# A change to a kernel

A Trainium2 kernel in raw Bass. Each change is traced through the code before it is run; then its result is given, and at the end why.

## The inputs

From the reference program:

~~~python
kernel_name = 'mk_gps_d2_gnn_r16_07cff4'
~~~

The reference program's inputs, by name, type and shape:

~~~text
x: float32 [3125, 256]
src: int32 [50000]
dst: int32 [50000]
L0_gnn_weight: float32 [256, 256]
L0_gnn_attn_l: float32 [4, 64]
L0_gnn_attn_r: float32 [4, 64]
L0_mix_w_qkv: float32 [768, 256, 5]
L0_mix_bn_gamma: float32 [768]
L0_mix_bn_beta: float32 [768]
L0_mix_w_dw: float32 [768, 1, 5]
L0_mix_w_pw: float32 [768, 32, 1]
L0_mix_w_res: float32 [256, 512, 1]
L0_mix_b_res: float32 [256]
L0_ffn_W_gat: float32 [256, 16]
L0_ffn_att_src: float32 [4, 4]
L0_ffn_att_dst: float32 [4, 4]
L0_ffn_b_gat: float32 [16]
L0_ffn_ln_gamma: float32 [16]
L0_ffn_ln_beta: float32 [16]
L0_ffn_W1: float32 [4, 256, 512]
L0_ffn_b1: float32 [4, 512]
L0_ffn_W2: float32 [4, 512, 256]
L0_ffn_b2: float32 [4, 256]
L0_ffn_edge_index: int32 [2, 65536]
L1_gnn_W_w: float32 [256, 256]
L1_gnn_W_b: float32 [256]
L1_gnn_a: float32 [256]
L1_mix_Wq: float32 [256, 256]
L1_mix_bq: float32 [256]
L1_mix_Wk: float32 [256, 256]
L1_mix_bk: float32 [256]
L1_mix_Wv: float32 [256, 256]
L1_mix_bv: float32 [256]
L1_mix_Wo: float32 [256, 256]
L1_mix_bo: float32 [256]
L1_mix_W1: float32 [256, 1024]
L1_mix_b1: float32 [1024]
L1_mix_W2: float32 [1024, 256]
L1_mix_b2: float32 [256]
L1_mix_ln1_g: float32 [256]
L1_mix_ln1_b: float32 [256]
L1_mix_ln2_g: float32 [256]
L1_mix_ln2_b: float32 [256]
L1_ffn_Wr: float32 [256, 8]
L1_ffn_W1s: float32 [256, 1024]
L1_ffn_b1s: float32 [1024]
L1_ffn_W2s: float32 [1024, 256]
L1_ffn_b2s: float32 [256]
L1_ffn_W1p: float32 [8, 256, 1024]
L1_ffn_b1p: float32 [8, 1024]
L1_ffn_W2p: float32 [8, 1024, 256]
L1_ffn_b2p: float32 [8, 256]
~~~

## The kernel

This version passes the check below. Parts that the changes do not touch are left out, as marked.

~~~python
import math
import numpy as np
import concourse.bass as bass
from concourse import mybir
from contextlib import ExitStack
FP32 = mybir.dt.float32
FP16 = mybir.dt.float16
BF16 = mybir.dt.bfloat16
I32 = mybir.dt.int32
ALU = mybir.AluOpType
ACT = mybir.ActivationFunctionType
AX = mybir.AxisListType
# ... lines 13 to 28 left out
BC = 16
class Net:
# ... lines 31 to 35 left out
    def sem(self, name):
        self.sems.append(self.nc.alloc_semaphore(name))
# ... lines 38 to 155 left out
def moments(dve, s3, mean, var, tmp, count):
# ... lines 157 to 162 left out
    dve.tensor_scalar(var, var, 1.0 / count, 1e-5, ALU.mult, ALU.add)
# ... lines 164 to 432 left out
class FirstMixer:
# ... lines 434 to 436 left out
    def __init__(self, m):
# ... lines 438 to 449 left out
        self.zeroed, self.w_ready, self.relued, self.z_made, self.z_kept, self.uv_root = (
            m.sem("a0_" + x) for x in ("zeroed", "w_ready", "relued", "z_made", "z_kept", "uv_root"))
# ... lines 452 to 474 left out
    def project(self, pe, g, j):
# ... lines 476 to 478 left out
        for b in range(3):
# ... lines 480 to 487 left out
            done.then_inc(self.z_made, 1)
    def keep_z(self, act, g, j):
        zj, U, zb = self.z[g % 2][:, j, :], self.U, self.zb
        for b in range(3):
            act.wait_ge(self.z_made, 3 * (g * self.G + j) + b + 1)
# ... lines 493 to 505 left out
def mix0_start(m, placing, mixer):
# ... lines 507 to 521 left out
    with nc.Block() as block:
# ... lines 523 to 609 left out
        def _(act):
# ... lines 611 to 617 left out
            def chunk(c):
# ... lines 619 to 621 left out
            for c in range(NCH + 1):
                chunk(c)
# ... lines 624 to 646 left out
def mix0_attention(m, routes, placing, mixer):
# ... lines 648 to 651 left out
    mixer.z.append(m.sb("a0_z1", [P, G * Z])[:, :].rearrange("p (g c) -> p g c", g=G))
# ... lines 653 to 816 left out
        self.tag, self.read, self.cols = tag, read, cols
# ... lines 818 to 912 left out
        cols, tag = ed.cols, ed.tag
        self.cols, self.nb = cols, cols // BC
# ... lines 915 to 1020 left out
        ed, cols = self.ed, self.cols
# ... lines 1022 to 1092 left out
        cols = self.cols
# ... lines 1094 to 1124 left out
        m, ed, cols = self.m, self.ed, self.cols
# ... lines 1126 to 1261 left out
class SortBeside(Sort):
# ... lines 1263 to 1268 left out
        cols, tag = ed.read, ed.tag
        self.cols, self.nb = ed.cols, cols // BC
# ... lines 1271 to 1316 left out
    def block_of(self, n):
        return divmod(n - self.rank_at, self.PACE)
# ... lines 1319 to 1344 left out
        ed, cols = self.ed, self.ed.read
# ... lines 1346 to 1422 left out
    def vector_slot(self, dve, n):
# ... lines 1424 to 1436 left out
        elif n >= self.rank_at:
# ... lines 1438 to 1459 left out
            elif self.move_at < n < self.end_at:
                t, h = divmod(n - self.move_at, 2)
# ... lines 1462 to 1466 left out
    def tensor_slot(self, pe, n):
# ... lines 1468 to 1481 left out
        elif n >= self.rank_at:
# ... lines 1483 to 1494 left out
            elif self.move_at <= n < self.end_at:
                self.tensor_half(pe, *divmod(n - self.move_at, 2))
# ... lines 1497 to 1504 left out
    def bank_free(self, pe, t, use):
        before, kind = divmod(t * self.USES + use - 2, self.USES)
# ... lines 1507 to 1548 left out
        m, cols = self.m, self.cols
# ... lines 1550 to 1570 left out
    def scalar_slot(self, act, n):
# ... lines 1572 to 1580 left out
        elif n >= self.rank_at:
# ... lines 1582 to 1592 left out
            elif n >= self.move_at:
                t, h = divmod(n - self.move_at, 2)
# ... lines 1595 to 1606 left out
class RowsByProducts:
    BLOCKS, GROUP = 5, 4
    def __init__(self, m, ed, G, W, first, saved, place):
# ... lines 1610 to 1618 left out
        self.part = [place(f"gp_part{i}", [128, NT * W]) for i in range(2)]
# ... lines 1620 to 1624 left out
    def use(self, n):
        g, kind = divmod(n - self.first, self.GROUP + 1)
# ... lines 1627 to 1635 left out
    def vector_thirds(self, dve):
        wide = lambda x: x[0:P, :].rearrange("p (w t) -> p t w", w=self.W)
        rest, whole = wide(self.part[0]), self.m.hg[:, :, 0:self.W]
# ... lines 1639 to 1649 left out
    def vector_take(self, dve, c):
        b, W = c // BC, self.W
        part = self.part[c % 2]
        dve.wait_ge(self.made, c + 1)
        by_word = lambda x: x.rearrange("p (w t) -> p w t", w=W)
        dve.tensor_tensor(by_word(part), by_word(self.bank[:, 0:NT * W]),
# ... lines 1656 to 1658 left out
        dve.tensor_reduce(self.G[:, self.lo + c, 0:W], by_word(part), AX.X, ALU.add)
# ... lines 1660 to 1742 left out
        H, cols = sp_.H, ed.cols
# ... lines 1744 to 1797 left out
        sp_, ed, cols, first = self.sp_, self.ed, self.ed.cols, self.first
# ... lines 1799 to 1818 left out
def join_nodes(m, tag, ed, sp_, H, F, GT, last, result, r_stored, add_nodes, own_e=None, early=None, late=None, then=None):
    nc, cols = m.nc, ed.cols
# ... lines 1821 to 1825 left out
    with Stage(m):
# ... lines 1827 to 1841 left out
        me, mc, mx, we, wc, ws, den, part = (m.sb(tag + x, [P, GT, H]) for x in (
# ... lines 1843 to 1848 left out
        with nc.Block() as block:
# ... lines 1850 to 1867 left out
            def _(dve):
# ... lines 1869 to 1914 left out
                for g in range(NG):
# ... lines 1916 to 1919 left out
                    for j in range(0, GT, per_bank):
# ... lines 1921 to 1926 left out
                        dve.tensor_copy(part[:, js, :], rc[:, :, HF:HF + H])
# ... lines 1928 to 1953 left out
                    dve.tensor_tensor(part[:, :, :], part[:, :, :], wc[:, :, :], ALU.mult)
                    dve.drain()
                    dve.tensor_tensor(den[:, :, :], den[:, :, :], part[:, :, :], ALU.add)
# ... lines 1957 to 1997 left out
                    bank, lo = in_bank(t)
                    if t >= 8 * per_bank:
                        pe.wait_ge(read, t - 8 * per_bank + 1)
                    pe.matmul(m.ps[bank][:P, lo:lo + W + 1], pick[:, t, :], row[:, :], start=True, stop=True
                              ).then_inc(carried, 1)
class GatNodes(NodeProduct):
    H, F = 4, 4
    AHEAD, LATE = 15, 16
    def __init__(self, m, hg, placing, spots, ex):
        self.placing, self.spots, self.ex = placing, spots, ex
        self.back = m.sb("gn_back", [128, COLS0])
        super().__init__(m, "gn", self.H * self.F + 2 * self.H)
        HF, H = self.H * self.F, self.H
        m.gat_src = m.dram("gat_src", [N, HF + H])
        self.hg = hg
        self.att = m.sb("gn_att", [128, 2, HF])
        self.prod = m.sb("gn_prod", [128, 2, K2, HF])
    def load(self, sp):
        io, HF = self.m.io, self.H * self.F
        self.loads(sp, self.w[:, :, 0:HF], io["L0_ffn_W_gat"].rearrange("(k p) d -> p k d", p=128))
        for i, name in enumerate(("L0_ffn_att_src", "L0_ffn_att_dst")):
            self.loads(sp, self.att[:, i, :], io[name].rearrange("h c -> (h c)").partition_broadcast(128))
        self.spots.bounds(sp)
        self.spots.clear(sp)
        self.ex.load(sp)
    def store(self, sp):
        m = self.m
        for t in range(0, NT, 5):
            ts = slice(t, t + 5)
            sp.wait_ge(self.kept, t + 5 + 4)
            self.stored.nodes(sp, m.gat_src.rearrange("(t p) c -> p t c", p=P)[:, ts, :], self.hg[:, ts, 0:20])
            self.stored.nodes(sp, m.gat_dst.rearrange("(t p) c -> p t c", p=P)[:, ts, :], self.hg[:, ts, 20:24])
            if t == 10:
                self.placing.load(sp, self.back[:, :])
        sp.wait_ge(self.stored.sem, self.stored.all)
    def after(self, dve):
        self.placing.add(dve, self.back[:, :])
    def beside(self, pool, normed):
        self.placing.send(pool, self.LATE)
        pool.wait_ge(self.spots.goal_ready, 1)
        pool.wait_ge(self.spots.cleared, 16)
        self.spots.place(pool, self.AHEAD, self.kept)
    def prepare(self, dve):
        w, H, HF = self.w, self.H, self.H * self.F
        self.spots.goals(dve)
        dve.wait_ge(self.loads.sem, 48)
        for i in range(2):
            for k in range(K2):
                dve.tensor_tensor(self.prod[:, i, k, :], w[:, k, 0:HF], self.att[:, i, :], ALU.mult)
        dve.drain()
        for i in range(2):
            for k in range(K2):
                dve.tensor_reduce(w[:, k, HF + H * i:HF + H * (i + 1)],
                                  self.prod[:, i, k, :].rearrange("p (h c) -> p h c", h=H), AX.X, ALU.add)
        dve.drain().then_inc(self.w_ready, 1)
    def rows(self, t):
        return self.hg[:, t, :]
def gat_edges(m, ed, ex, near, arena, next_edges, next_lists, placing):
    nc, io = m.nc, m.io
    H, F, cols = 4, 4, ed.cols
    HF, W = H * F, H * F + 2 * H
    nb = cols // BC
    m.agg0 = m.sb("agg0", [P, NT, HF])
    m.gate_par = m.sb("gt_par", [P, 3, HF])
    gate_loads = Loads(m, "gt_loaded")
    with Stage(m):
        last = m.sb("ge_last", [128, W])
        G = near[:, :].rearrange("p (t w) -> p t w", w=W)
        spread = Spread(m, "ge", ed, H)
        own_e = m.sb("ge_own_e", [P, NT, H])
        result = m.dram("ge_result", [128 * cols, W])
        r_stored = m.sem("ge_r_stored")
        with Stage(m):
            m.gat_dst = m.dram("gat_dst", [N, H])
            s = SpreadLogits(m, "gs", ed, spread, m.gat_dst, m.hg[:, :, 20:24])
            with Stage(m):
                layer_norm(m, "ln1", GatNodes(m, m.hg, placing, s, ex))
            s1 = SortBeside(m, next_edges, *next_lists, arena.take)
            PARTS = ((0, 144), (144, 272), (272, 400), (400, 512))
            dec = m.sb("ge_dec", [128, 144, H])
# ... lines 2078 to 2083 stand in the diff
            e_ready, e_exp, summed = (m.sem("ge_" + x) for x in ("e_ready", "e_exp", "summed"))
            with nc.Block() as block:
                @block.sync
                def _(sp):
                    def keep(q):
                        cs = slice(*PARTS[q])
                        sp.wait_ge(summed, q + 1)
                        sp.dma_start(result.rearrange("(p t) w -> p t w", p=128)[:, cs, :], G[:, cs, :]).then_inc(r_stored, 16)
                    s1.load(sp)
                    x_saved.nodes(sp, x_kept, m.X[:, :])
                    s1.lines(sp)
                    s.collect(sp)
                    for i, name in enumerate(("L0_ffn_b_gat", "L0_ffn_ln_gamma", "L0_ffn_ln_beta")):
                        gate_loads(sp, m.gate_par[:, i, :], io[name].partition_broadcast(P))
                    n = 0
                    for q in range(ex.CHUNKS):
                        ex.store(sp, q)
                        if q % ex.PER == ex.PER - 1 and q // ex.PER < 2:
                            ex.load(sp, (q // ex.PER + 2,))
                        for n in range(n, n + ex.CT + ex.tiles_of(q)):
                            if n == s1.rank_at:
                                s1.starts(sp)
                            if s1.keys_due(n) is not None:
                                s1.keys(sp, s1.keys_due(n))
                            if n == by.end_at + 1:
                                sp.wait_ge(by.filled, 1)
                                x_back.nodes(sp, m.X[:, :], x_kept)
                        n += 1
                        if q == 28:
                            keep(0)
                        elif q == 44:
                            keep(1)
                        elif q == 46:
                            sp.wait_ge(r_stored, 32)
                            ex.expert_stored(sp, 0)
                            ex.reload(sp, 0)
                    keep(2)
                    sp.wait_ge(s1.pre3, 1)
                    ex.expert_stored(sp, 1)
                    ex.reload(sp, 1)
                    keep(3)
                    sp.wait_ge(x_back.sem, x_back.all)
                    sp.wait_ge(gate_loads.sem, gate_loads.all)
                    sp.wait_ge(s1.start_stored, 16)
                    ex.expert_stored(sp, ex.E - 1)
                @block.gpsimd
                def _(pool):
                    def gather(t):
# ... lines 2132 to 2137 stand in the diff
                    s.place(pool, NT - s.sent)
                    gather(0)
                    s.first_own(pool)
                    for t in range(1, nb - by.BLOCKS):
                        gather(t)
                @block.vector
                def _(dve):
                    mx = G[:, :, HF + H:W]
                    def scores(q):
                        lo, hi = PARTS[q]
                        e = spread.ke[:, lo:hi, :]
                        blocks_done = min(hi // BC, nb - by.BLOCKS)
                        for j in range(2):
                            dve.wait_ge(rows[j], 16 * BC * ((blocks_done + 1 - j) // 2))
                        dve.tensor_tensor(e, G[:, lo:hi, HF:HF + H], e, ALU.add)
                        dve.drain()
                        dve.scalar_tensor_tensor(e, e, 0.2, e, ALU.mult, ALU.max)
                        dve.drain()
                    def maxima(q):
                        lo, hi = PARTS[q]
                        e, d = spread.ke[:, lo:hi, :], dec_of(q)
                        for h in range(H):
                            dve.tensor_tensor_scan(mx[:, lo:hi, h], spread.pen[:, lo:hi], e[:, :, h],
                                                   mx[:, lo - 1, h:h + 1] if q else -BIG, ALU.add, ALU.max)
                        dve.drain()
                        if q == 0:
                            dve.memset(d[:, 0, :], 0.0)
                        first = 1 if q == 0 else 0
                        dve.tensor_tensor(d[:, first:, :], mx[:, lo + first - 1:hi - 1, :], mx[:, lo + first:hi, :],
                                          ALU.subtract)
                        dve.tensor_tensor(e, e, mx[:, lo:hi, :], ALU.subtract)
                        dve.drain()
                        wide = spread.cont[:, lo:hi].unsqueeze(2).broadcast_to((128, hi - lo, H))
                        dve.tensor_tensor(d, d, wide, ALU.mult)
                        dve.drain().then_inc(e_ready, 1)
                    def weigh(q):
                        lo, hi = PARTS[q]
                        e, d = spread.ke[:, lo:hi, :], dec_of(q)
                        dve.wait_ge(e_exp, q + 1)
                        dve.tensor_tensor(d, d, spread.cont[:, lo:hi].unsqueeze(2).broadcast_to((128, hi - lo, H)), ALU.mult)
                        for h in range(H):
                            f = G[:, lo:hi, h * F:(h + 1) * F]
                            dve.tensor_tensor(f, f, e[:, :, h].unsqueeze(2).broadcast_to((128, hi - lo, F)), ALU.mult)
                        dve.drain()
                    def sums(q, heads):
                        lo, hi = PARTS[q]
                        e, d = spread.ke[:, lo:hi, :], dec_of(q)
                        for h in heads:
                            for f in (*range(h * F, (h + 1) * F), HF + h):
                                dve.tensor_tensor_scan(G[:, lo:hi, f], d[:, :, h], G[:, lo:hi, f] if f < HF else e[:, :, h],
                                                       G[:, lo - 1, f:f + 1] if q else 0.0, ALU.mult, ALU.add)
                        if H - 1 in heads:
                            dve.drain().then_inc(summed, 1)
                    def between(dve, n):
                        if n == SPREAD_AT:
                            s.spread(dve)
                            dve.drain()
                        for q in range(len(PART_AT)):
                            if n == PART_AT[q]:
                                scores(q)
                            elif n == PART_AT[q] + 2:
                                maxima(q)
                            elif n == PART_AT[q] + 6:
                                weigh(q)
                            elif n == PART_AT[q] + 8:
                                sums(q, (0, 1))
                            elif n == PART_AT[q] + 10:
                                sums(q, (2, 3))
                    s.positions(dve)
                    dve.tensor_tensor(own_e[:, :, :], m.hg[:, :, 16:20], m.hg[:, :, 20:24], ALU.add)
                    dve.drain()
                    dve.scalar_tensor_tensor(own_e[:, :, :], own_e[:, :, :], 0.2, own_e[:, :, :], ALU.mult, ALU.max)
                    s1.vector_begin(dve)
                    n = 0
                    for q in range(ex.CHUNKS):
                        for j in range(ex.CT):
                            if j < ex.tiles_of(q):
                                ex.vector_down(dve, q, j)
                                between(dve, n)
                                s1.vector_slot(dve, n)
                                by.vector_slot(dve, n)
                                n += 1
                            if q + 1 < ex.CHUNKS:
                                between(dve, n)
                                s1.vector_slot(dve, n)
                                by.vector_slot(dve, n)
# ... lines 2224 to 2231 left out
                def _(pe):
# ... lines 2233 to 2235 left out
                    for q in range(ex.CHUNKS):
                        for j in range(ex.CT):
                            if j < ex.tiles_of(q):
                                ex.tensor_down(pe, q, j)
                                s1.tensor_slot(pe, n)
                                by.tensor_slot(pe, n)
                                n += 1
                            if q + 1 < ex.CHUNKS:
                                ex.tensor_up(pe, q + 1, j)
                                s1.tensor_slot(pe, n)
                                by.tensor_slot(pe, n)
# ... lines 2247 to 2249 left out
                def _(act):
# ... lines 2251 to 2263 left out
                    for q in range(ex.CHUNKS):
                        for j in range(ex.CT):
                            if j < ex.tiles_of(q):
                                between(act, n)
                                s1.scalar_slot(act, n)
                                by.scalar_slot(act, n)
                                n += 1
                            if q + 1 < ex.CHUNKS:
# ... lines 2272 to 2274 left out
                                by.scalar_slot(act, n)
# ... lines 2276 to 2322 left out
class Gates0:
    H, E, C = 4, 4, 16
# ... lines 2325 to 2389 left out
        FC, self.ring = F // 128, ring
# ... lines 2391 to 2404 left out
class Experts0:
    E, FC, CT = 4, 4, 2
    PER = -(-NT // CT)
    CHUNKS = E * PER
    def __init__(self, m, near, arena):
        self.m = m
        self.w = ExpertWeights(m, "x0", 512, 2, arena.take)
        self.hT = arena.take("x0_hT", [128, 2 * self.FC, self.CT * P])
        self.out = arena.take("x0_out", [128, 2 * self.CT, D])
# ... lines 2414 to 2417 left out
        self.up, self.acted, self.down, self.kept = (m.sem("x0_" + x) for x in ("up", "acted", "down", "kept"))
# ... lines 2419 to 2424 left out
    def tiles_of(self, q):
        return min(self.CT, NT - q % self.PER * self.CT)
    def tile(self, q, j):
        e, c = divmod(q, self.PER)
        return e * NT + c * self.CT + j
    def store(self, sp, q):
        e, c = divmod(q, self.PER)
        n = self.tiles_of(q)
        sp.wait_ge(self.kept, self.tile(q, n - 1) + 1)
        by_rows(sp, self.y_dram[e][:, c * self.CT * D:(c * self.CT + n) * D],
                self.out[:P, q % 2 * self.CT:q % 2 * self.CT + n, :].rearrange("p t d -> p (t d)"), self.stored[q % 2])
# ... lines 2436 to 2438 left out
    def behind(self, eng, event):
        q, kind = divmod(event, 2 * self.CT)
        if 0 <= q < self.CHUNKS:
            j = kind // 2
            if kind % 2 == 0 and j < self.tiles_of(q):
                eng.wait_ge(self.kept, self.tile(q, j) + 1)
            elif kind % 2 and q + 1 < self.CHUNKS:
                eng.wait_ge(self.acted, 2 * (q + 1) + j + 1)
    def reload(self, eng, e):
        by_rows(eng, self.place[e], self.y_dram[e], self.back)
    def tensor_up(self, pe, q, i):
        m, w = self.m, self.w
        e, c = divmod(q, self.PER)
# ... lines 2452 to 2454 left out
        if 2 * q + i >= 2:
            pe.wait_ge(self.acted, 2 * q + i - 1)
        for f in (2 * i, 2 * i + 1):
            for k in range(K2):
                lo = k * N + c * self.CT * P
                last = pe.matmul(m.ps[2 + i][:, f % 2 * self.CT * P:f % 2 * self.CT * P + n],
                                 w.w1[e % 2][:, k, f * 128:(f + 1) * 128], m.XT[:, lo:lo + n], start=k == 0, stop=k == K2 - 1)
        last.then_inc(self.up, 1)
    def tensor_down(self, pe, q, j):
        m, w, FC = self.m, self.w, self.FC
        t, e = self.tile(q, j), q // self.PER
        pe.wait_ge(self.acted, 2 * (q + 1))
# ... lines 2467 to 2472 left out
    def scalar_up(self, act, q, i):
        e, n = q // self.PER, self.tiles_of(q) * P
        act.wait_ge(self.up, 2 * q + i + 1)
        for f in (2 * i, 2 * i + 1):
            last = act.activation(self.hT[:, q % 2 * self.FC + f, 0:n],
                                  self.m.ps[2 + i][:, f % 2 * self.CT * P:f % 2 * self.CT * P + n], ACT.Gelu,
                                  bias=self.w.b1[e % 2][:, f:f + 1])
        last.then_inc(self.acted, 1)
    def vector_down(self, dve, q, j):
# ... lines 2482 to 2485 left out
        dve.tensor_tensor(self.out[:P, q % 2 * self.CT + j, :], self.m.ps[4 + t % 2][:P, 0:D], self.w.b2[e % 2][:, :],
# ... lines 2487 to 2504 left out
class Ffn1:
    E, FC, S = 8, FF // 128, TS // 128
    FIRST, GROUP, HERE, B, SCALED = 5, 5, 15, 3, 2
    BETWEEN = (5, 7, 9, 11, 13, 15, 17, 19)
    def __init__(self, m, r):
        self.m, self.r = m, r
        E, FC, S = self.E, self.FC, self.S
# ... lines 2512 to 2519 left out
        self.count, self.before, self.pos, self.pick = (m.sb("x1_" + x, [128, NT, E]) for x in ("count", "before", "pos", "pick"))
# ... lines 2521 to 2545 left out
        self.up, self.acted, self.down, self.read = (m.sem("xs_" + x) for x in ("up", "acted", "down", "read"))
# ... lines 2547 to 2776 left out
    def vector_routes(self, dve):
        m, r, E, TL, sel = self.m, self.r, self.E, self.r.tiles, self.sel[:, :, :]
        TOP = float(1 << 15)
        count, before, pos, pick = self.count, self.before, self.pos, self.pick
        need, num, rest, end, slot, row = self.need, self.num, self.rest, self.end, self.slot, self.row
        dve.wait_ge(self.counted, 1)
        dve.tensor_copy(count[:, :, :], m.ps[7][:, 256:256 + NT * E].rearrange("p (t e) -> p t e", e=E))
        dve.drain()
        for e in range(E):
            dve.tensor_tensor_scan(before[:, :, e], m.ones[:, 0:NT], count[:, :, e], 0.0, ALU.mult, ALU.add)
# ... lines 2787 to 2789 left out
        dve.tensor_tensor(before[:, :, :], before[:, :, :], count[:, :, :], ALU.subtract)
# ... lines 2791 to 2830 left out
    def tensor(self, pe):
        m, w, r, FC, S, E = self.m, self.w, self.r, self.FC, self.S, self.E
# ... lines 2833 to 2838 left out
        def up_part(c, f):
            n = self.width(c)
            if c * FC + f >= 4:
                pe.wait_ge(self.acted, c * FC + f - 3)
# ... lines 2843 to 2849 left out
        def down(c):
            pe.wait_ge(self.acted, (c + 1) * FC)
# ... lines 2852 to 2930 left out
    def scalar(self, act):
        m, w, r, FC, S = self.m, self.w, self.r, self.FC, self.S
        xt = m.XT[:, :].rearrange("p (k n) -> p k n", k=K2)
        def hidden_part(c, f):
            n = self.width(c)
            act.wait_ge(self.up, c * FC + f + 1)
            act.activation(self.sT[c % 2][:, f, 0:n], m.ps[f % 4][:, 0:n], ACT.Gelu, bias=w.b1[0][:, f:f + 1]
                           ).then_inc(self.acted, 1)
# ... lines 2939 to 2971 left out
class NodesBetween:
    H, F = 2, 128
# ... lines 2974 to 2976 left out
        self.m, self.ex, self.ed, self.ROW = m, ex, ed, D + 2 * self.H
# ... lines 2978 to 3013 left out
    def sync(self, sp):
# ... lines 3015 to 3021 left out
        for i in range(2):
            half = io["L1_gnn_a"][(1 - i) * F:(2 - i) * F].partition_broadcast(128)
            for h in range(H):
                self.loads(sp, self.att[:, i, h * F:(h + 1) * F], half)
# ... lines 3026 to 3195 left out
def join_rows(m, tag, ed, sp_, last, result):
    nc, cols, H, F = m.nc, ed.cols, sp_.H, 128
# ... lines 3198 to 3200 left out
    BANKS, PER = 6, 512 // HF
    with Stage(m):
# ... lines 3203 to 3215 left out
        me, mc, mx, we, wc, den, part, nothing = (m.sb(tag + x, [P, NT, H]) for x in (
# ... lines 3217 to 3226 left out
        with nc.Block() as block:
# ... lines 3228 to 3239 left out
            def _(dve):
# ... lines 3241 to 3291 left out
                def logits(g):
# ... lines 3293 to 3300 left out
                    dve.tensor_copy(part[:, ts, :], smalls[g][:, :, 0:H])
# ... lines 3302 to 3312 left out
                def shares(g):
# ... lines 3314 to 3319 left out
                    dve.tensor_tensor(part[:, ts, :], part[:, ts, :], wc[:, ts, :], ALU.mult)
                    dve.drain()
                    dve.tensor_tensor(den[:, ts, :], den[:, ts, :], part[:, ts, :], ALU.add)
# ... lines 3323 to 3393 left out
    H, F, cols = 2, 128, ed.cols
# ... lines 3395 to 3401 left out
class Mix1:
# ... lines 3403 to 3452 left out
    def keys_tensor(self, pe):
# ... lines 3454 to 3457 left out
        def keys(t):
            if t >= 4:
                pe.wait_ge(self.kx, t - 3)
            for half, w in ((0, self.wk), (1, self.wv)):
                for k in range(K2):
                    last = pe.matmul(m.ps[t % 4][:P, half * D:(half + 1) * D], m.XT[:, k * N + t * P:k * N + (t + 1) * P],
# ... lines 3464 to 3484 left out
            act.copy(self.v1[t % 3][:, :, 0:128], self.m.ps[t % 4][:P, D:2 * D].rearrange("p (k c) -> p k c", k=K2)
                     ).then_inc(self.kx, 1)
            beside(t)
    def keys_vector(self, dve, beside):
        m, bkv = self.m, self.bkv
        dve.wait_ge(self.loads_kv.sem, self.loads_kv.all)
        for v1 in self.v1:
            dve.memset(v1[:, :, 128:129], 1.0)
        def take(t):
            j, bank = t % 2, m.ps[t % 4]
            dve.wait_ge(self.made, t + 1)
            dve.tensor_tensor(self.k_raw[j][:, :], bank[:P, 0:D], bkv[:P, 0, :], ALU.add)
            dve.drain()
            dve.tensor_scalar(self.k_low[j][:, :], self.k_raw[j][:, :], 0.0, None, ALU.min)
            dve.drain().then_inc(self.klow, 1)
        def finish(t):
            j = t % 2
            dve.wait_ge(self.kexp, t + 1)
            if t >= 2:
                dve.wait_ge(self.kv_used, t - 1)
            dve.scalar_tensor_tensor(self.kp[j][:, :], self.k_raw[j][:, :], 0.0, self.k_low[j][:, :], ALU.max, ALU.add)
            dve.drain().then_inc(self.kv_in, 1)
        take(0)
        for t in range(NT):
            if t + 1 < NT:
                take(t + 1)
            finish(t)
            beside(t)
        dve.wait_ge(self.kv_used, NT)
        dve.wait_ge(self.mask_ready, 1)
        for k in range(K2):
            dve.scalar_tensor_tensor(self.kv[:, k, :], bkv[:, 1, k * 128:(k + 1) * 128], m.ps[4 + k][:, 128:129],
                                     m.ps[4 + k][:, 0:128], ALU.mult, ALU.add)
            dve.tensor_scalar(self.ks[:, k, :], self.bmask[:, :], m.ps[4 + k][:, 128:129], None, ALU.mult)
        dve.drain()
        for k in range(K2):
            dve.tensor_tensor(self.kv[:, k, :], self.kv[:, k, :], self.bmask[:, :], ALU.mult)
        dve.wait_ge(self.loads.sem, self.loads.all)
        dve.tensor_scalar(self.nbq[:, :], self.bq[:, :], -1.0, None, ALU.mult)
        dve.drain().then_inc(self.kv_ready, 1)
def sums_and_mix1(m, ed, spread, result, last):
    nc = m.nc
    H, F, cols = 2, 128, ed.cols
    HF, W = D, D + 2 * H
    FC = FF // 128
    CT = 2
    CW = CT * P
    nb = -(-cols // BC)
    span = lambda t: (t * BC, min((t + 1) * BC, cols))
    R = 4
    LAST = NT // CT
    assert nb == NT
    own_blocks = ((1, 2), (3, 4), (5, 6), (7, 8), (9,), (10, 11), (12,), (13, 14), (15, 16), (17,), (18, 19), (20, 21), (22,))
    POSITIONS, SPREAD, LOGITS, FIRST = 4, 6, 8, 9
    HALF = BC // 2
    with Stage(m):
        room = m.sb("m1_room", [128, Mix1.WORDS])
        hT = room[:, 0:FC * CW].rearrange("p (f c) -> p f c", f=FC)
        qr, ql, oT = (room[:, (FC + i * K2) * CW:(FC + (i + 1) * K2) * CW].rearrange("p (k c) -> p k c", k=K2) for i in range(3))
        x = Mix1(m, room)
        edges = SpreadLogits(m, "hs", ed, spread, m.s_dram, None)
        buf = [m.sb(f"he_buf{i}", [128, BC, W]) for i in range(R)]
        e = [m.sb(f"he_e{i}", [128, BC + 1, H]) for i in range(R)]
        top, den = (m.sb("he_" + k, [128, H]) for k in ("top", "den_in"))
        xt = m.XT[:, :].rearrange("p (k n) -> p k n", k=K2)
        tiles_of = lambda c: CT if c < LAST else 1
        width = lambda c: tiles_of(c) * P
        yT = lambda c: xt[:, :, c * CW:c * CW + width(c)]
        y1 = m.sb("m1_y1", [P, CT, D])
        y2 = [m.sb(f"m1_y2{i}", [P, CT, D]) for i in range(2)]
        st, mv = (m.sb(f"m1_{n}", [P, CT, d]) for n, d in (("st", 6), ("mv", 2)))
        rs = [m.sb(f"m1_rs{i}", [P, CT]) for i in range(3)]
        rows, stored = ([m.sem(f"he_{k}{i}") for i in range(R)] for k in ("rows", "stored"))
        e_ready, e_exp, weighted, summed = (m.sem("he_" + k) for k in ("e_ready", "e_exp", "weighted", "summed"))
        names = ("v_made", "z_made", "q_made", "q_phi", "o_ready", "o_made2", "y_ready", "y_turned", "y_moved", "up", "acted",
                 "f_made", "f_read", "var0", "std0", "var1", "std1")
        S = {k: m.sem("m2_" + k) for k in names}
        halves = lambda bank, w: bank.rearrange("p (k c) -> p k c", k=2)[:, :, 0:w]
        two = lambda bank, w, size=CW: halves(bank[:, 0:2 * size], w)
        out_of = lambda bank, j: bank[:P, j * D:(j + 1) * D]
# ... lines 3565 to 3579 stand in the diff
                    if t >= R:
                        pool.wait_ge(stored[j], 16 * (t // R))
# ... lines 3582 to 3589 stand in the diff
                                                in_offset=bass.IndirectOffsetOnAxis(ap=ed.other[:, t * BC + c:t * BC + c + 1],
                                                                                    axis=0)).then_inc(rows[j], 16)
                x.mask(pool)
                gather(0)
                edges.first_own(pool)
                for t in range(1, nb):
                    gather(t)
            @block.sync
            def _(sp):
                x.load_keys(sp)
                edges.bounds(sp)
                edges.reload(sp)
                x.load(sp)
                for t in range(nb):
                    sp.wait_ge(summed, t + 1)
                    sp.dma_start(result.rearrange("(p t) w -> p t w", p=128)[:, slice(*span(t)), :],
                                 buf[t % R][:, 0:span(t)[1] - t * BC, :]).then_inc(stored[t % R], 16)
                for j in range(R):
                    sp.wait_ge(stored[j], 16 * len(range(j, nb, R)))
            @block.tensor
            def _(pe):
                def queries(c):
                    for o in range(K2):
                        for k in range(K2):
                            done = pe.matmul(two(m.ps[0], width(c))[:, o, :], x.wq[:, k, o * 128:(o + 1) * 128], yT(c)[:, k, :],
                                             start=k == 0, stop=k == K2 - 1)
                    done.then_inc(S["q_made"], 1)
                def values(c):
                    w = width(c)
                    pe.wait_ge(S["q_phi"], c + 1)
                    for o in range(K2):
                        pe.matmul(two(m.ps[1], w)[:, o, :], x.ks[:, o, :], qr[:, o, 0:w], start=True, stop=False)
                        done = pe.matmul(two(m.ps[1], w)[:, o, :], x.ks[:, o, :], ql[:, o, 0:w], start=False, stop=True)
                    done.then_inc(S["z_made"], 1)
                    for o in range(K2):
                        pe.matmul(two(m.ps[2], w)[:, o, :], x.kv[:, o, :], qr[:, o, 0:w], start=True, stop=False)
                        done = pe.matmul(two(m.ps[2], w)[:, o, :], x.kv[:, o, :], ql[:, o, 0:w], start=False, stop=True)
                    done.then_inc(S["v_made"], 1)
                def output(c):
                    pe.wait_ge(S["o_ready"], c + 1)
                    for j in range(tiles_of(c)):
                        t, out = c * CT + j, out_of(m.ps[6], j)
                        pe.matmul(out, m.ones[0:1, 0:P], x.rows[:, 0, :], start=True, stop=False)
                        pe.matmul(out, m.ident[:P, :P], m.XN[:, t * D:(t + 1) * D], start=False, stop=False)
                        for k in range(K2):
                            done = pe.matmul(out, oT[:, k, j * P:(j + 1) * P], x.wo[:, k, :], start=False, stop=k == K2 - 1)
                    done.then_inc(S["o_made2"], 1)
                def turn(c):
                    pe.wait_ge(S["y_ready"], c + 1)
                    for k in range(K2):
                        for j in range(tiles_of(c)):
                            done = pe.transpose(two(m.ps[3], width(c))[:, k, j * P:(j + 1) * P], y1[:, j, k * 128:(k + 1) * 128],
                                                m.ident[:P, :P])
                    done.then_inc(S["y_turned"], 1)
                def up(c, part):
                    pe.wait_ge(S["y_moved"], c + 1)
                    for f in range(part * FC // 2, (part + 1) * FC // 2):
                        if f % 2 == 0 and (c or f >= 4):
                            pe.wait_ge(S["acted"], c * FC + f - 2)
                        for k in range(K2):
                            done = pe.matmul(two(m.ps[4 + f // 2 % 2], width(c))[:, f % 2, :], x.w1[:, k, f * 128:(f + 1) * 128],
                                             yT(c)[:, k, :], start=k == 0, stop=k == K2 - 1)
                        done.then_inc(S["up"], 1)
                def down(c):
                    pe.wait_ge(S["acted"], c * FC + FC)
                    if c:
                        pe.wait_ge(S["f_read"], c)
                    for j in range(tiles_of(c)):
                        out = out_of(m.ps[7], j)
                        pe.matmul(out, m.ones[0:1, 0:P], x.rows[:, 1, :], start=True, stop=False)
                        for k in range(K2):
                            pe.matmul(out[:, k * 128:(k + 1) * 128], yT(c)[:, k, j * P:(j + 1) * P], m.ident[:, :],
                                      start=False, stop=False)
                        for f in range(FC):
                            done = pe.matmul(out, hT[:, f, j * P:(j + 1) * P], x.w2[:, f, :], start=False, stop=f == FC - 1)
                    done.then_inc(S["f_made"], 1)
                x.keys_tensor(pe)
                pe.wait_ge(x.loads.sem, x.loads.all)
                queries(0)
                pe.wait_ge(x.kv_ready, 1)
                for c in range(LAST + 1):
# ... lines 3671 to 3676 left out
                    if c < LAST:
# ... lines 3678 to 3681 left out
                up(LAST, 0)
                up(LAST, 1)
                down(LAST)
            @block.scalar
            def _(act):
                def weigh_exp(t):
                    j = t % R
# ... lines 3689 to 3691 left out
                def weigh_columns(t, lo, hi):
                    j = t % R
# ... lines 3694 to 3706 left out
                def queries(c):
                    w = width(c)
                    act.wait_ge(S["q_made"], c + 1)
                    if c:
                        act.wait_ge(S["v_made"], c)
# ... lines 3712 to 3716 left out
                    act.activation(ql[:, :, 0:w], ql[:, :, 0:w], ACT.Exp, scale=-1.0).then_inc(S["q_phi"], 1)
# ... lines 3718 to 3724 left out
                def hidden(c, part):
                    w = width(c)
                    for f in range(part * FC // 2, (part + 1) * FC // 2):
                        if f % 2 == 0:
                            act.wait_ge(S["up"], c * FC + f + 2)
                        act.activation(hT[:, f, 0:w], two(m.ps[4 + f // 2 % 2], w)[:, f % 2, :], ACT.Relu,
                                       bias=x.b1[:, f:f + 1]).then_inc(S["acted"], 1)
# ... lines 3732 to 3738 left out
                for c in range(LAST + 1):
# ... lines 3740 to 3757 left out
                    if c < LAST:
                        queries(c + 1)
                move(LAST)
                root(LAST - 1, 1, rs[(LAST - 1) % 2])
                hidden(LAST, 0)
                hidden(LAST, 1)
                weigh(nb - 2)
                root(LAST, 1, rs[LAST % 2])
                weigh(nb - 1)
            @block.vector
            def _(dve):
                def logits(t):
                    j = t % R
# ... lines 3771 to 3773 left out
                    dve.wait_ge(rows[j], 16 * (BC * (t // R) + hi - lo))
# ... lines 3775 to 3791 left out
                def sums_first(t):
                    j = t % R
                    lo, hi = span(t)
                    v, first = buf[j][:, 0:hi - lo, :], e[j][:, BC, :]
                    old = buf[(t - 1) % R][:, BC - 1, :] if t else last
# ... lines 3797 to 3808 left out
                def sums_columns(t, start, end):
                    lo, hi = span(t)
                    v = buf[t % R][:, 0:hi - lo, :]
# ... lines 3812 to 3842 left out
                def reciprocals(c):
                    z = x.recip[:, :, 0:width(c)]
                    dve.wait_ge(S["z_made"], c + 1)
# ... lines 3846 to 3849 left out
                def attention(c):
                    w = width(c)
                    dve.wait_ge(S["v_made"], c + 1)
                    dve.tensor_tensor(oT[:, :, 0:w], two(m.ps[2], w), x.recip[:, :, 0:w], ALU.mult)
                    dve.drain().then_inc(S["o_ready"], 1)
                def first_variance(c):
                    dve.wait_ge(S["o_made2"], c + 1)
                    variance(c, m.ps[6], rs[2]).then_inc(S["var0"], 1)
                def first_norm(c):
                    nt, r = tiles_of(c), rs[2]
                    dve.wait_ge(S["std0"], c + 1)
# ... lines 3861 to 3865 left out
                    dve.drain().then_inc(S["y_ready"], 1)
# ... lines 3867 to 3873 left out
                def second_norm(c):
# ... lines 3875 to 3878 left out
                    for j in range(nt):
                        xx = m.X[:, (c * CT + j) * D:(c * CT + j + 1) * D]
# ... lines 3881 to 3886 left out
                for c in range(LAST + 1):
# ... lines 3888 to 3906 left out
                    if c < LAST:
                        logits(own_blocks[c + 1][0])
                logits(nb - 2)
                second_norm(LAST - 1)
                sums(nb - 2)
                second_variance(LAST)
                second_norm(LAST)
                logits(nb - 1)
                sums(nb - 1)
                dve.tensor_copy(last[:, 0:HF + H], buf[(nb - 1) % R][:, cols - 1 - (nb - 1) * BC, 0:HF + H])
# ... lines 3917 to 3959 left out
def pack_experts(W1, b1, W2, b2):
    E, _, F = W1.shape
# ... lines 3962 to 3976 left out
    cols = lambda v: np.ascontiguousarray(v.reshape(-1, 128).T)
# ... lines 3978 to 3986 left out
def kernel(**inputs):
# ... lines 3988 to 3991 left out
    io = {k: nc.dram_tensor("in_" + k, a.shape, mybir.dt.from_np(a.dtype), kind="ExternalInput").ap()
          for k, a in arrays.items()}
    io["out"] = nc.dram_tensor("out", (N, D), FP32, kind="ExternalOutput").ap()
# ... lines 3995 to 3997 left out
~~~

## The check

Each version is built for the chip and then run in the instruction-level simulator with its race detector on. The run must end, and the outputs must be finite and agree with the reference within bounds. A version can fail by a data race, a semaphore race, a deadlock, NaN or inf, wrong values, a read of memory that it has not written, or a refusal by the build. The simulator fills memory that was never written with NaN and refuses most reads of bytes that still belong to an earlier tile.

## Change 1, to the kernel above

~~~diff
--- before.py
+++ after.py
@@ -2078,6 +2078,7 @@
             x_kept = m.dram("x_kept", [P, NT * D])
             x_saved, x_back = Loads(m, "ge_x_saved"), Loads(m, "ge_x_back")
             by = RowsByProducts(m, ed, G, HF + H, s1.rank_at, x_saved, Arena(m.XA, NT * D).take)
+            EVENTS, SLACK = 2 * ex.CT * ex.CHUNKS, 6
             SPREAD_AT, PART_AT = 64, (86, 150, 187)
             dec_of = lambda q: dec[:, 0:PARTS[q][1] - PARTS[q][0], :]
             rows = [m.sem(f"ge_rows{i}") for i in range(2)]
@@ -2132,6 +2133,8 @@
                         if t >= 2:
                             pool.wait_ge(rows[t % 2], 16 * BC * (t // 2))
                         for c in range(t * BC, (t + 1) * BC):
+                            if c % 2 == 0:
+                                ex.behind(pool, c * EVENTS // (cols - by.n) - SLACK)
                             pool.indirect_dma_start(out=G[:, c, 0:HF + H], out_offset=None, in_=m.gat_src,
                                                     in_offset=bass.IndirectOffsetOnAxis(ap=ed.other[:, c:c + 1], axis=0)
                                                     ).then_inc(rows[t % 2], 16)
@@ -3565,15 +3568,17 @@
         with nc.Block() as block:
             @block.gpsimd
             def _(pool):
-                def behind(c, half, column):
-                    if half:
-                        due = {4: ("std0", c + 1), 7: ("y_ready", c + 1), 9: ("q_phi", c + 2), 12: ("z_made", c + 2),
-                               14: ("v_made", c + 2), 15: ("o_ready", c + 2)}
-                    else:
-                        due = {6: ("acted", c * FC + 2), 8: ("acted", c * FC + 4), 9: ("acted", c * FC + 6),
-                               11: ("acted", c * FC + FC), 14: ("var0", c + 2)}
-                    if column in due and due[column][1] > 0:
-                        name, count = due[column]
+                def behind(t, column):
+                    chunk, part = divmod((t + column / BC - 3.4) / 1.63 - 0.35, 1)
+                    chunk = int(chunk)
+                    steps = [(0.12, "z_made", chunk + 1), (0.17, "v_made", chunk + 1), (0.40, "o_made2", chunk + 1),
+                             (0.85, "y_ready", chunk + 1)]
+                    if chunk:
+                        steps += [(0.35, "acted", (chunk - 1) * FC + FC // 2), (0.55, "acted", chunk * FC)]
+                    if chunk < LAST:
+                        steps.append((0.60, "q_made", chunk + 2))
+                    name, count = max([step for step in steps if step[0] <= part] or [(0.0, "y_ready", chunk)])[1:]
+                    if chunk >= 0 and count > 0:
                         pool.wait_ge(S[name], count)
                 def gather(t):
                     j = t % R
@@ -3582,8 +3587,8 @@
                     for c in range(span(t)[1] - t * BC):
                         if t >= R and c == BC - 1:
                             pool.wait_ge(summed, t - R + 2)
-                        if t >= R:
-                            behind((t - 6) // 2, (t + 1) % 2, c)
+                        if t >= R and c % 3 == 1:
+                            behind(t, c)
                         elif t * BC + c >= 14 and c % 2 == 0:
                             pool.wait_ge(x.kv_in, math.floor(0.46 * (t * BC + c) - 4.6))
                         pool.indirect_dma_start(out=buf[j][:, c, 0:HF + H], out_offset=None, in_=m.wh_dram,
~~~

### Trace

1. The diff in order.
 - `gat_edges`: new names `EVENTS, SLACK = 2 * ex.CT * ex.CHUNKS, 6`.
 - `gather` there: on even `c`, `ex.behind(pool, ...)` adds a Pool wait on `x0_kept` or `x0_acted` before the indirect DMA into `G[:, c, 0:HF + H]`.
 - `sums_and_mix1`: `behind(c, half, column)` becomes `behind(t, column)`, waiting on one of `z_made`, `v_made`, `o_made2`, `y_ready`, `acted`, `q_made`.
 - `gather` there: the call runs for `t >= R and c % 3 == 1`. No tile, bank, shape or increment changes.

2. Sizes. `own_blocks` ends at 22 and the tail does `nb - 2` and `nb - 1`, so nb = NT = 25 and LAST = 12, matching its 13 entries. `Experts0`: CT = 2, PER = 13, CHUNKS = 52, EVENTS = 208. `PARTS` ends at 512, so cols = 512 and nb = 32. The gather loop covers t = 0..26, c = 0..431. The assignment of `by.n` is in a left-out line; with `BLOCKS = 5` and BC = 16 the consistent value is 80, giving divisor 432.

3. Events. c = 0 gives -6, so q = -2 and `if 0 <= q < self.CHUNKS` skips it. c = 14 gives 6 - 6 = 0: `kept >= tile(0, 0) + 1` = 1. c = 430 gives 207 - 6 = 201: q = 50, kind 1, `acted >= 2 * 51 + 0 + 1` = 103, below the 104 increments in total. No wait exceeds what is produced.

4. Can a Pool wait sit behind a Vector wait on the same gathers? `scores(q)` runs at slots 86, 150, 187 and waits on 9, 17 and 25 blocks. An ordinary q holds 4 slots, the last q of each of the first three experts 3, so each of these takes 51.
 - Part 0: c <= 143, last event 142*208//432 - 6 = 62: q = 15, kind 2, `kept` for tile (15, 1). q = 15 starts at slot 51 + 8 = 59, so this tile is at slot 61, before 86.
 - Part 1: c <= 271, event 130 - 6 = 124: q = 31, kind 0, slot 102 + 20 = 122, before 150.
 - Part 2: c <= 399, event 191 - 6 = 185: q = 46, kind 1, `acted >= 95`, made by `scalar_up(47, 0)` at slot 153 + 28 + 1 = 182, before 187.
 The tightest gap is five slots, and all are on the safe side. Part 3 is not in `PART_AT`; its gather waits end inside the expert loop, and `scores(3)` is not called in the printed loop.

5. Can the expert stream itself wait on the gathers by another path? `keep(0)` on sync runs after q = 28 and needs part 0 summed at slot 96; q = 28 lies near slot 110. `keep(1)` is after q = 44 (slot 173) against part 1 summed at 160. The gathers those sums need were released earlier by step 4. The loads of expert 3's weights are issued by sync after q = 25, before either `keep`.

6. `s.first_own(pool)` follows `gather(0)`, which now needs `kept >= 1`, and that follows `s.positions(dve)` on Vector. Would positions need first_own? Both bodies are left out. The printed order shows `s.place` before `gather(0)` and `s.collect(sp)` free of the new waits; `s.spread`, the natural consumer of the first own rows, is at slot 64, long after tile 0. Nothing printed shows a cycle; some uncertainty remains here.

7. Mixer arithmetic: x = (t + col/16 - 3.4)/1.63 - 0.35. For t = 4, column 1, x = 0.056: no step qualifies, the default is `("y_ready", 0)`, and count 0 means no wait. Column 13: 0.517, giving `o_made2 >= 1`. The first elements of `steps` are distinct, so `max` never compares names; `int(chunk)` keeps counts whole. Every chosen name is a key of `S`.

8. Does gather(t) wait for an event later than `logits(t)`? The first block of chunk c + 1 is needed at the end of chunk c, so x at column 13 must stay below that chunk.
 - t = 5 (chunk 2): 1.13, `z_made >= 2`, from chunk 1's start.
 - t = 7 (3): 2.36. t = 9 (4): 3.58, `acted >= 3 * FC`, the hidden units of chunk 2, which run one chunk late since `up(LAST, ...)` follows the loop.
 - t = 10 (5): 4.20. t = 12 (6): 5.42. t = 13 (7): 6.04. t = 15 (8): 7.27. t = 17 (9): 8.49. t = 18 (10): 9.11. t = 20 (11): 10.33. t = 22 (12): 11.56.
 All stay below the chunk. Second blocks stay below their own chunk too: t = 6 has 1.74 against 2, used inside chunk 2; t = 8 has 2.97 (`y_ready >= 3`), used inside chunk 3; t = 21 has 10.95, used inside chunk 11.

9. Tail: t = 23 gives 12.17, `v_made >= 13`, made by `values(12)`; `logits(23)` follows the Vector loop. t = 24 gives at most 12.79; `chunk < LAST` is false, so `acted >= 12 * FC`, the hidden units of chunk 11, before `logits(24)`. Both counts are reached. The exact order inside a chunk is in left-out lines; for first blocks the waited events belong to the chunk whose final printed Vector call is that `logits`, after `first_norm` and `attention`.

10. What went with the removed waits? The old `behind` was the only user of `std0`, `q_phi` and `var0` on Pool. Reuse of `buf[j]` is guarded by `pool.wait_ge(stored[j], 16 * (t // R))`, and column 15, which the next block's `sums_first` reads, by `pool.wait_ge(summed, t - R + 2)`; both remain. `rows[j]` increments also stay behind `stored[j]`. So no byte loses its guard.

11. Semaphore legality: the new lines only wait with `wait_ge`; the printed increments of `acted` are all from ScalarE, and `z_made`, `v_made`, `o_made2`, `q_made` all from TensorE. The Trainium skill states that matmuls complete in program order and that the ScalarE queue is strict FIFO, so a count names one event. The gathers in `gat_edges` keep their `rows[t % 2]` wait and their distinct `G` columns.

12. Weighing: the change adds pacing waits only. The riskiest is gather c = 398 waiting `acted >= 95` before slot 187, closed by slot 182 in step 4; next is `first_own` behind `kept >= 1`, whose bodies are unprinted. The forecast is a pass, with deadlock as the main remaining risk.

Verdict before the run: it passes the check (chance of passing: 83 in 100).

### Result

The version deadlocked.

~~~text
DeadlockException: Deadlock detected!
simulate(): machine quiescent with 42 timeline(s) still parked — deadlock:
  core 0 I-17977: parked on SemWait { wait: SyncWait { sync_type: semaphore, id: 105, ant_name: Some("m1_kv_in"), wait_mode: sem_ge_imm, wait_value: Some(27), wait_reg: None }, receive_overhead_ns: 8 }
  core 0 I-19230: parked on SemWait { wait: SyncWait { sync_type: semaphore, id: 130, ant_name: Some("he_summed"), wait_mode: sem_ge_imm, wait_value: Some(4), wait_reg: None }, receive_overhead_ns: 0 }
  core 0 I-19602: parked on SemWait { wait: SyncWait { sync_type: semaphore, id: 137, ant_name: Some("m2_y_ready"), wait_mode: sem_ge_imm, wait_value: Some(2), wait_reg: None }, receive_overhead_ns: 29 }
[cut]
~~~

## Trying a fix

The first line parks on `m1_kv_in` >= 27, but `finish(t)` raises `kv_in` only NT = 25 times. Change 1 put `c % 3 == 1` into `if t >= R`, so later blocks' other even columns now fall to the `elif` meant for t < R. At t = 4, c = 6 the count is floor(0.46 * 70 - 4.6) = 27; c = 2 asks for 25 and c = 4 takes `behind`. Block 4 is never fully gathered, so `logits(4)` cannot finish. `he_summed` >= 4 fits sync's store of block 3, `m2_y_ready` >= 2 fits `turn(1)`; both likely follow from it. The message is cut after these three. The repair must confine the `kv_in` pacing to t < R and keep the new `behind` columns. Capping the count would leave a stray wait; the printed `gat_edges` gather has no such `elif`.

~~~diff
--- before.py
+++ after.py
@@ -3590,5 +3590,5 @@
                         if t >= R and c % 3 == 1:
                             behind(t, c)
-                        elif t * BC + c >= 14 and c % 2 == 0:
+                        elif t < R and t * BC + c >= 14 and c % 2 == 0:
                             pool.wait_ge(x.kv_in, math.floor(0.46 * (t * BC + c) - 4.6))
                         pool.indirect_dma_start(out=buf[j][:, c, 0:HF + H], out_offset=None, in_=m.wh_dram,
~~~

With t < R the largest `kv_in` count is at t = 3, c = 14: floor(0.46 * 62 - 4.6) = 23, below 25. Later blocks wait only through `behind`, on columns 1, 4, 7, 10 and 13, plus the kept `stored` and `summed` guards. Its counts belong to chunks before each block's `logits`, up to `acted` >= 12 * FC in block 24. The remaining risk is a cycle through the left-out order inside a chunk, hidden so far by block 4. Chance of passing: 90 in 100.

The patched version passed the check.

The run confirms that confining the `kv_in` pacing to t < R ends the deadlock. The patched version was not run on a chip. The patch cures the fault and gives up nothing. The forecast's "chunks before each block's `logits`" is false: block 5 waits for `z_made` >= 2, made in chunk 1, and `logits(5)` closes that same chunk.

## Why change 1 failed

The deciding rule comes from the code: a wait for at least a count can never end when the count exceeds all the increments that the program makes. Before the change the test was a plain `if t >= R:`, which sent every later column to `behind`. The `elif` was therefore reached only in the first R blocks, where its counts stay below the total. A chip would hang too: the Trainium skill's page on debugging hangs names unsatisfiable semaphore waits as a cause.

The trace in hindsight. Step 1 recorded that "the call runs for `t >= R and c % 3 == 1`" and never said where the other columns go. Steps 7 to 9 then tested only the counts inside the new `behind`, and step 12 concluded "the change adds pacing waits only". It was assumed that narrowing the `if` merely skipped waits.

The `elif` printed just below the call belongs to that same test and should have been evaluated for t >= R. Step 2 had already derived NT = 25, and the `kv_in` increment stands in the printed `finish`.

Step 10 compared the removed waits and missed these added ones. Step 11's list of increments omits `kv_in` as well. Step 9's "Both counts are reached" fails in this version, since Pool never gets to t = 23.

The event arithmetic of steps 3, 4 and 8 recounts correctly, and the waits it covers also stand in the patched version. Deadlock was named as the main remaining risk, but attached to gather c = 398 and to `first_own`.

To carry over. When a condition with an `elif` below it is narrowed, evaluate the `elif` for the values that newly fall through, and compare each wait count with the semaphore's total increments.
